# A change to a kernel

A Trainium2 kernel in raw Bass. Each change is traced through the code before it is run; then its result is given, and at the end why.

## The inputs

From the reference program:

~~~python
kernel_name = 'mk_xattn_ffn_d2_seqx_r2_98ad44'
~~~

The reference program's inputs, by name, type and shape:

~~~text
x: float32 [4, 1024, 512]
ctx_1024: float32 [4, 64, 512]
mask_BxS2_bf1: bool [4, 64]
L0_ffn_rhs: float32 [512, 512]
L1_xattn_Wq: float32 [512, 1024]
L1_xattn_Wk: float32 [512, 1024]
L1_xattn_Wv: float32 [512, 1024]
L1_xattn_Wo: float32 [1024, 512]
L1_xattn_inv_temp: float32 [16]
L1_ffn_router_w: float32 [2, 8, 512]
L1_ffn_router_b: float32 [2, 8]
L1_ffn_expert_w: float32 [2, 8, 512, 512]
L1_ffn_expert_b: float32 [2, 8, 512]
~~~

## The kernel

This version passes the check below. Parts that the changes do not touch are left out, as marked.

~~~python
import concourse.bass as bass
from concourse import mybir
from contextlib import ExitStack
P = 128
BATCH, SEQ, D = 4, 1024, 512
KV = 64
HEADS, DH = 16, 64
TOPK = 32
EXPERTS, LAYERS, CHOICES = 8, 2, 2
TOKENS = BATCH * SEQ
TILES = TOKENS // P
TPB = SEQ // P
DC = D // P
PAIRS = HEADS // 2
G = 2
GROUPS = TILES // G
GPB = GROUPS // BATCH
SLOTS = (CHOICES * TOKENS + EXPERTS * (P - 1)) // P
# ... lines 19 to 24 left out
TAKEN = -3.4e38
# ... lines 26 to 33 left out
AX = mybir.AxisListType
HELD = {}
def wait_for(eng, sem, count):
    eng.wait_ge(sem, count)
    if not isinstance(count, int):
        eng.sem_inc(HELD["waited"], 1)
def free_slot(eng, released, t, depth, per=1):
    if not isinstance(t, int) or t >= depth:
        wait_for(eng, released, (t - depth + 1) * per)
def pipeline(eng, count, stages, slots=2):
    first = min(lag for lag, _ in stages)
    last = max(lag for lag, _ in stages) + count
    cuts = {first, last}
    for lag, _ in stages:
        cuts |= {lag, lag + slots, lag + count}
    cuts = sorted(cuts)
    def window(w, place, live):
        for lag, stage in live:
            stage(w - lag, (place - lag) % slots)
    for a, b in zip(cuts, cuts[1:]):
        live = [(lag, stage) for lag, stage in stages if lag <= a < lag + count]
        looped = (b - a) // slots * slots if all(a - lag >= slots for lag, _ in live) else 0
        if looped >= 2 * slots:
            with eng.Fori(0, looped // slots) as body:
                for n in range(slots):
                    window(body * slots + (a + n), a + n, live)
            a += looped
        for w in range(a, b):
            window(w, w, live)
def build(nc, x, ctxT, ctx, mask, rhs, WqT, Wk, Wv, Wo, inv_temp, rwT, rb, ewT, eb, out):
    top = ExitStack()
    with top:
# ... lines 66 to 73 left out
            def sb(name, shape, dt=fp32):
                return stack.enter_context(nc.sbuf_tensor(name, shape, dt))
            def ps(name, shape, dt=fp32):
                return stack.enter_context(nc.psum_tensor(name, shape, dt))
            def sem(name):
                if not recycle:
                    return stack.enter_context(nc.semaphore(name))
                used.append(nc.alloc_semaphore(name))
                return used[-1]
            return stack, sb, ps, sem
        keep, sb, ps, sem = scope()
        top.enter_context(keep)
        X = sb("X", [P, TILES, D])
# ... lines 87 to 89 left out
        maskrow = sb("maskrow", [1, BATCH, HEADS // 2, KV], bf16)
# ... lines 91 to 96 left out
        with attention:
            KT = asb("KT", [P, PAIRS, BATCH * KV])
            VT = asb("VT", [P, PAIRS, BATCH * KV])
            kv_prep(nc, scope, KT, VT, ctxT, Wk, Wv, inv_temp)
            phase_a(nc, scope, X, x, ctxT, ctx, ident, mhalf)
            phase_b(nc, scope, X, rhs, identb, mhalf)
            phase_c(nc, scope, X, KT, VT, WqT, Wo, ident, mhalf, maskrow, onesrow)
        routing, rsb, _, _ = scope()
        with routing:
            R = Routing(rsb)
            W = rsb("expert_W", [P, EXPERTS, DC, D])
            for layer in range(LAYERS):
                route(nc, scope, R, layer, X, W, ident, mhalf, rwT, rb, ewT, hidden, made)
                experts(nc, scope, R, layer, W, ident, eb, hidden, made)
            combine(nc, scope, R, X, made, out)
def constants(nc, scope, ident, identb, mhalf, onesrow, maskrow, mask):
    stack, sb, ps, sem = scope()
    with stack:
        m8 = sb("m8", [1, BATCH, KV], u8)
# ... lines 116 to 134 left out
        def _(dve):
            dve.wait_ge(mask_in, 16)
            for n in range(HEADS // 2):
                dve.tensor_scalar(maskrow[0:1, :, n, :], m8[0:1, :, :], 1.0, -MASKED, ALU.subtract, ALU.mult)
def kv_prep(nc, scope, KT, VT, ctxT, Wk, Wv, inv_temp):
    stack, sb, ps, sem = scope()
    with stack:
        cT = sb("cT", [P, DC, BATCH * KV])
        wk = sb("wk", [P, DC, HEADS * DH])
        wv = sb("wv", [P, DC, HEADS * DH])
# ... lines 145 to 165 left out
        def _(pe):
# ... lines 167 to 169 left out
            for p in range(PAIRS):
                for w, acc, done, released in ((wk, pk, k_mm, k_out), (wv, pv, v_mm, v_out)):
                    free_slot(pe, released, p, 2)
                    for k in range(DC):
                        mm = pe.matmul(acc[:, p % 2, 0:BATCH * KV], w[:, k, p * P:(p + 1) * P], cT[:, k, :],
# ... lines 175 to 177 left out
        def _(act):
            act.wait_ge(it_done, 1)
            for p in range(PAIRS):
                act.wait_ge(k_mm, p + 1)
                act.activation(KT[:, p, :], pk[:, p % 2, 0:BATCH * KV], ACT.Identity,
                               scale=it8[:, p:p + 1]).then_inc(k_out, 1)
        @block.vector
        def _(dve):
            dve.wait_ge(it_in, 16)
            dve.tensor_scalar(it8[:, :], it[:, :], DH ** -0.5, None, ALU.mult).then_inc(it_done, 1)
            for p in range(PAIRS):
                dve.wait_ge(v_mm, p + 1)
                dve.tensor_copy(VT[:, p, :], pv[:, p % 2, 0:BATCH * KV]).then_inc(v_out, 1)
def rstd_steps(pool, rstd, nmr, mv, mhalf, chain, base, done):
    pool.tensor_scalar(rstd, mv[:, :, 1], LN_EPS, None, ALU.add).then_inc(chain, 1)
    pool.tensor_scalar(nmr, mv[:, :, 0], -1.0, None, ALU.mult).then_inc(chain, 1)
# ... lines 194 to 196 left out
    pool.tensor_tensor(nmr, nmr, rstd, ALU.mult).then_inc(done, 1)
def phase_a(nc, scope, X, x, ctxT, ctx, ident, mhalf):
    stack, sb, ps, sem = scope()
    with stack:
        DEEP = 4
        cT = sb("a_cT", [P, DC, BATCH * KV])
        cn = sb("a_cn", [KV, BATCH, D])
# ... lines 204 to 209 left out
        nmax = sb("a_nmax", [P, DEEP, G])
        probs = sb("a_probs", [P, DEEP, G, KV])
        Z = sb("a_Z", [P, DEEP, G])
        rZ = sb("a_rZ", [P, DEEP, G])
        pT = sb("a_pT", [KV, DEEP, G, P])
        psT = ps("a_psT", [P, G, DC, P])
        psS = ps("a_psS", [P, 2, 512])
# ... lines 217 to 228 left out
        nmax_done = sem("a_nmax_done")
# ... lines 230 to 237 left out
        S = psS[:, :, 0:G * KV].rearrange("p n (g s) -> p n g s", g=G)
        PT = psP[0:KV, :, 0:G * P].rearrange("p n (g s) -> p n g s", g=G)
        @block.sync
        def _(sp):
            sp.dma_start(cT[:, :, :], ctxT.rearrange("(k p) n -> p k n", p=P)).then_inc(c_in, 16)
            sp.dma_start(cn[:, :, :], ctx.rearrange("(b s) d -> s b d", b=BATCH)).then_inc(c_in, 16)
            def load(i, s):
                if not isinstance(i, int) or i >= DEEP:
                    wait_for(sp, x_in[s], (i // DEEP) * 16)
                sp.dma_start(X[:, bass.ds(i * G, G), :], xv[:, bass.ds(i * G, G), :]).then_inc(x_in[s], 16)
            pipeline(sp, GROUPS, [(0, load)], DEEP)
        @block.vector
        def _(dve):
            def stats(i, s):
                wait_for(dve, x_in[s], (i // DEEP + 1) * 16)
                free_slot(dve, rstd_done, i, DEEP)
                for g in range(G):
                    last = dve.bn_stats(bn[:, s, g, :], X[:, i * G + g, :])
# ... lines 256 to 260 left out
            def row_max(i, s):
                wait_for(dve, s_mm, i + 1)
                free_slot(dve, p_done, i, DEEP)
                dve.tensor_reduce(nmax[:, s, :], S[:, s % 2, :, :], AX.X, ALU.max, negate=True).then_inc(nmax_done, 1)
# ... lines 265 to 268 left out
            def residual(i, s):
                wait_for(dve, o_mm, i + 1)
                wait_for(dve, rZ_done, i + 1)
                for g in range(G):
                    xt = X[:, i * G + g, :]
                    last = dve.scalar_tensor_tensor(xt, psO[:, g, :], rZ[:, s, g:g + 1], xt, ALU.mult, ALU.add)
                last.then_inc(x_done, 1)
            pipeline(dve, GROUPS, [(4, row_max), (0, stats), (5, inverse), (6, residual)], DEEP)
        @block.gpsimd
        def _(pool):
            def rstds(i, s):
# ... lines 280 to 283 left out
            pipeline(pool, GROUPS, [(0, rstds)], DEEP)
        @block.scalar
        def _(act):
            def norm(i, s):
                wait_for(act, rstd_done, i + 1)
                free_slot(act, yT_mm, i, 2)
                for g in range(G):
                    last = act.activation(y[:, s % 2, g, :], X[:, i * G + g, :], ACT.Identity,
                                          bias=nmr[:, s, g:g + 1], scale=rstd[:, s, g:g + 1])
                last.then_inc(y_done, 1)
            def copy_yT(i, s):
                wait_for(act, yT_mm, i + 1)
                free_slot(act, s_mm, i, 2)
                act.activation(yT[:, s % 2, :, :, :], psT[:, :, :, :], ACT.Copy).then_inc(yT_done, 1)
            def exps(i, s):
                wait_for(act, nmax_done, i + 1)
                free_slot(act, pT_mm, i, DEEP)
                free_slot(act, rZ_done, i, DEEP)
                for g in range(G):
                    last = act.activation(probs[:, s, g, :], S[:, s % 2, g, :], ACT.Exp, bias=nmax[:, s, g:g + 1],
                                          accum_out=Z[:, s, g:g + 1])
                last.then_inc(p_done, 1)
            def copy_pT(i, s):
                wait_for(act, pT_mm, i + 1)
                free_slot(act, o_mm, i, DEEP)
                act.activation(pT[:, s, :, :], PT[:, s % 2, :, :], ACT.Copy).then_inc(pT_done, 1)
            pipeline(act, GROUPS, [(1, norm), (2, copy_yT), (4, exps), (5, copy_pT)], DEEP)
        @block.tensor
        def _(pe):
# ... lines 313 to 320 left out
            def scores(i, s):
                wait_for(pe, yT_done, i + 1)
                free_slot(pe, p_done, i, 2)
                for g in range(G):
                    for k in range(DC):
                        mm = pe.matmul(S[:, s % 2, g, :], yT[:, s % 2, g, k, :],
                                       cT[:, k, bass.ds((i // GPB) * KV, KV)], start=(k == 0), stop=(k == DC - 1))
# ... lines 328 to 340 left out
            pipeline(pe, GROUPS, [(2, transpose_y), (5, transpose_p), (6, values), (3, scores)], DEEP)
def phase_b(nc, scope, X, rhs, identb, mhalf):
    stack, sb, ps, sem = scope()
    with stack:
        DEEP = 4
# ... lines 346 to 357 left out
        scale = sb("b_scale", [P, 2 * DEEP, G])
# ... lines 359 to 388 left out
        def _(dve):
            dve.memset(minus_round[:, :], -ROUND).then_inc(w_chain, 1)
            dve.wait_ge(w_in, 16)
            dve.tensor_reduce(wabs[:, 0, :], w[:, :, :].rearrange("p k n -> p n k"), AX.X, ALU.max,
                              apply_absolute_value=True).then_inc(w_chain, 1)
            dve.wait_ge(wmax_done, 1)
            dve.tensor_scalar(wscale[:, :], wmax[:, :], 1e-12, 1.0 / INT8_MAX, ALU.max, ALU.mult).then_inc(w_chain, 1)
# ... lines 396 to 398 left out
            for k in range(DC):
                dve.tensor_tensor(w[:, k, :], w[:, k, :], winv[:, :], ALU.mult).then_inc(w_chain, 1)
# ... lines 401 to 406 left out
            def stats(i, s):
                free_slot(dve, rstd_done, i, DEEP)
                for g in range(G):
                    last = dve.bn_stats(bn[:, s, g, :], X[:, i * G + g, :])
# ... lines 411 to 415 left out
            def quantize(i, s):
                wait_for(dve, y_done, i + 1)
                dve.tensor_reduce(amax[:, s, :], y[:, s, :, :], AX.X, ALU.max,
                                  apply_absolute_value=True).then_inc(sc_chain, 1)
                wait_for(dve, sc_chain, i * 4 + 1)
                dve.tensor_scalar(scale[:, i % (2 * DEEP), :], amax[:, s, :], 1e-12, 1.0 / INT8_MAX, ALU.max,
                                  ALU.mult).then_inc(sc_chain, 1)
                wait_for(dve, sc_chain, i * 4 + 2)
                dve.reciprocal(inv[:, s, :], scale[:, i % (2 * DEEP), :]).then_inc(sc_chain, 1)
                wait_for(dve, sc_chain, i * 4 + 3)
                for g in range(G):
                    yt = y[:, s, g, :]
                    last = dve.tensor_scalar(yt, yt, inv[:, s, g:g + 1], INT8_MAX, ALU.mult, ALU.min)
                last.then_inc(sc_chain, 1)
                wait_for(dve, sc_chain, i * 4 + 4)
                dve.tensor_scalar(y[:, s, :, :], y[:, s, :, :], -INT8_MAX, ROUND, ALU.max,
                                  ALU.add).then_inc(v_done, 1)
            def rescale(i, s):
                wait_for(dve, o_mm, i + 1)
                free_slot(dve, x_done, i, 2)
                for g in range(G):
# ... lines 437 to 443 stand in the diff
            pool.partition_all_reduce(wmax[:, :], wabs[:, 0, :], P, bass.bass_isa.ReduceOp.max).then_inc(wmax_done, 1)
            def rstds(i, s):
                wait_for(pool, mv_done, i + 1)
                free_slot(pool, y_done, i, DEEP)
                rstd_steps(pool, rstd[:, s, :], nmr[:, s, :], mv[:, s, :, :], mhalf[:, 0:G],
                           chain, i * 3, rstd_done)
            def residual(i, s):
# ... lines 451 to 457 stand in the diff
                wait_for(act, rstd_done, i + 1)
                free_slot(act, q_done, i, DEEP)
                for g in range(G):
                    last = act.activation(y[:, s, g, :], X[:, i * G + g, :], ACT.Identity,
                                          bias=nmr[:, s, g:g + 1], scale=rstd[:, s, g:g + 1])
                last.then_inc(y_done, 1)
            def unround(i, s):
                wait_for(act, v_done, i + 1)
                free_slot(act, qT_mm, i, 2)
                act.activation(q[:, s % 2, :, :], y[:, s, :, :], ACT.Identity,
                               bias=minus_round[:, :]).then_inc(q_done, 1)
            def copy_qT(i, s):
                wait_for(act, qT_mm, i + 1)
                free_slot(act, o_mm, i, 2)
                act.activation(qT[:, s % 2, :, :, :], psT[:, s % 2, :, :, :], ACT.Copy).then_inc(qT_done, 1)
            act.wait_ge(w_chain, 1)
            pipeline(act, GROUPS, [(1, norm), (4, copy_qT), (3, unround)], DEEP)
        @block.tensor
        def _(pe):
# ... lines 477 to 481 left out
                    for k in range(DC):
                        mm = pe.transpose(psT[:, s % 2, g, k, :], q[:, s % 2, g, k * P:(k + 1) * P], identb[:, :])
                mm.then_inc(qT_mm, 1)
            def product(i, s):
                wait_for(pe, qT_done, i + 1)
                free_slot(pe, d_done, i, 2)
                for g in range(G):
                    for k in range(DC):
                        mm = pe.matmul(psO[:, s % 2, g, :], qT[:, s % 2, g, k, :], wq[:, k, :],
                                       start=(k == 0), stop=(k == DC - 1))
                mm.then_inc(o_mm, 1)
            pipeline(pe, GROUPS, [(4, transpose_q), (4, product)], DEEP)
# ... lines 494 to 499 stand in the diff
        KB = sb("c_KB", [P, 2, P])
        VB = sb("c_VB", [P, 2, P])
        wo = sb("c_wo", [P, 2, D])
        bn = sb("c_bn", [P, 2, 1, 6])
        mv = sb("c_mv", [P, 2, 1, 2])
        rstd = sb("c_rstd", [P, 2, 1])
        nmr = sb("c_nmr", [P, 2, 1])
# ... lines 507 to 515 stand in the diff
        den = sb("c_den", [P, HEADS])
        rden = sb("c_rden", [P, HEADS])
        aT = sb("c_aT", [P, PAIRS, P])
        psY = ps("c_psY", [P, DC, P])
        psS = ps("c_psS", [P, HEADS, KV])
        psA = ps("c_psA", [P, PAIRS, P])
        psO = ps("c_psO", [P, D])
        psM = ps("c_psM", [P, DC, P])
        psU = ps("c_psU", [P, D])
        wq_in = sem("c_wq_in")
        wo_in = sem("c_wo_in")
        blocks_zero = sem("c_blocks_zero")
        kb_done = sem("c_kb_done")
        vb_done = sem("c_vb_done")
        m_mm = sem("c_m_mm")
        m_done = sem("c_m_done")
        u_mm = sem("c_u_mm")
        u_done = sem("c_u_done")
        bn_done = sem("c_bn_done")
        mv_done = sem("c_mv_done")
        chain = sem("c_chain")
        rstd_done = sem("c_rstd_done")
        y_done = sem("c_y_done")
        yT_mm = sem("c_yT_mm")
# ... lines 540 to 547 stand in the diff
        den_done = sem("c_den_done")
        rden_done = sem("c_rden_done")
        a_done = sem("c_a_done")
        aT_mm = sem("c_aT_mm")
        aT_done = sem("c_aT_done")
        o_mm = sem("c_o_mm")
# ... lines 554 to 561 stand in the diff
            def load_wq(u, s):
                free_slot(sp, m_mm, u, 2)
                sp.dma_start(wq[:, s, :], WqT[bass.ds((u % PAIRS) * P, P), :]).then_inc(wq_in, 16)
                wait_for(sp, wq_in, (u + 1) * 16)
            def load_wo(u, s):
                free_slot(sp, u_mm, u, 2)
                sp.dma_start(wo[:, s, :], Wo[bass.ds((u % PAIRS) * P, P), :]).then_inc(wo_in, 16)
                wait_for(sp, wo_in, (u + 1) * 16)
            pipeline(sp, PREPS, [(-8, load_wq), (-5, load_wo)])
        @block.vector
        def _(dve):
            def stats(t, s):
                free_slot(dve, rstd_done, t, 2)
                dve.bn_stats(bn[:, s, 0, :], X[:, t, :]).then_inc(bn_done, 1)
                wait_for(dve, bn_done, t + 1)
                dve.bn_aggr(mv[:, s, 0, :], bn[:, s, 0, :]).then_inc(mv_done, 1)
            def residual(t, s):
# ... lines 579 to 615 stand in the diff
            def rstds(t, s):
                wait_for(pool, mv_done, t + 1)
# ... lines 618 to 627 stand in the diff
                pool.tensor_scalar(den[:, :], Z[:, :], NORM_EPS, None, ALU.mult).then_inc(den_chain, 1)
                wait_for(pool, den_chain, t + 1)
                pool.tensor_tensor(den[:, :], den[:, :], kept[:, :], ALU.add).then_inc(den_done, 1)
            def normalize(t, s):
                wait_for(pool, rden_done, t + 1)
                e = E[:, s, :, :]
# ... lines 634 to 640 stand in the diff
                wait_for(act, rstd_done, t + 1)
                free_slot(act, yT_mm, t, 1)
                act.activation(y[:, :], X[:, t, :], ACT.Identity, bias=nmr[:, s, :],
                               scale=rstd[:, s, :]).then_inc(y_done, 1)
            def copy_yT(t, s):
                wait_for(act, yT_mm, t + 1)
                free_slot(act, s_mm, t, 2)
                act.activation(yT[:, s, :, :], psY[:, :, :], ACT.Copy).then_inc(yT_done, 1)
            def copy_M(u, s):
                wait_for(act, m_mm, u + 1)
                act.activation(M[:, (u // PAIRS) % 2, :, bass.ds((u % PAIRS) * P, P)], psM[:, :, :],
                               ACT.Copy).then_inc(m_done, 1)
            def copy_U(u, s):
# ... lines 654 to 664 stand in the diff
                wait_for(act, aT_mm, t + 1)
                free_slot(act, o_mm, t, 1)
                act.activation(aT[:, :, :], psA[:, :, :], ACT.Copy).then_inc(aT_done, 1)
# ... lines 668 to 673 stand in the diff
                for h in range(2):
                    at = slice(h * DH, (h + 1) * DH)
                    last = act.activation(B[at, s, at], T[at, u % PAIRS, bass.ds((u // PAIRS) * KV, KV)],
                                          ACT.Copy)
                last.then_inc(done, 1)
            def spread_K(u, s):
                spread(u, s, KT, KB, m_mm, kb_done)
            def spread_V(u, s):
                spread(u, s, VT, VB, u_mm, vb_done)
            act.wait_ge(blocks_zero, 2)
            pipeline(act, TILES, [(5, copy_aT), (-8, spread_K), (-5, spread_V), (1, norm), (3, exps), (2, copy_S),
                                  (1, copy_yT), (-7, copy_M), (-4, copy_U)])
        @block.tensor
        def _(pe):
            def scores(t, s):
# ... lines 689 to 691 left out
                for n in range(2):
                    half = psS[:, n * HALF:(n + 1) * HALF, :]
# ... lines 694 to 717 left out
            def transpose_a(t, s):
                wait_for(pe, a_done, t + 1)
                free_slot(pe, aT_done, t, 1)
                a = E[:, s, :, :].rearrange("p h s -> p (h s)")
# ... lines 722 to 732 left out
            pipeline(pe, TILES, [(5, transpose_a), (2, scores), (5, values), (1, transpose_y), (-7, make_M),
                                 (-4, make_U)])
class Routing:
    def __init__(self, sb):
# ... lines 737 to 739 left out
        self.eid = sb("r_eid", [P, EXPERTS])
        self.follows = sb("r_follows", [P, EXPERTS, TILES])
        self.token = sb("r_token", [P, TILES])
        self.lane = sb("r_lane", [P, P], fp16)
        self.first = sb("r_first", [P, SLOTS], fp16)
        self.pos = sb("r_pos", [P, TILES, CHOICES], u32)
        self.tokens = sb("r_tokens", [P, SLOTS], u32)
        self.expert_of = sb("r_expert_of", [1, SLOTS], i32)
def gather_rows(pool, done, R, t, s, idx, picked, rows, made):
    pool.tensor_copy(idx[:, s, :, :], R.pos[:, bass.ds(t * G, G), :]).then_inc(picked, 1)
    wait_for(pool, picked, t + 1)
    for g in range(G):
        for c in range(CHOICES):
            pool.indirect_dma_start(rows[:, s, g, c, :], None, made,
                                    bass.IndirectOffsetOnAxis(ap=idx[:, s, g, c:c + 1], axis=0)).then_inc(done[s], 16)
def route(nc, scope, R, layer, X, W, ident, mhalf, rwT, rb, ewT, hidden, made):
    stack, sb, ps, sem = scope(recycle=True)
    with stack:
        L = f"r{layer}_"
        DEEP = 4
        PICKS = TILES * CHOICES
        CHUNK = 8
        CHUNKS = PICKS // CHUNK
        rw = sb(L + "rw", [P, DC, EXPERTS])
        rbr = sb(L + "rbr", [1, EXPERTS])
        rows = sb(L + "rows", [P, DEEP, G, CHOICES, D])
        h = rows[:, :, :, 0, :]
        hT = sb(L + "hT", [P, 2, G, DC, P])
        logits = sb(L + "logits", [P, TILES, EXPERTS])
        best = sb(L + "best", [P, TILES, 8])
        which = sb(L + "which", [P, TILES, 8], u32)
        whichf = sb(L + "whichf", [P, TILES, CHOICES])
        hot = sb(L + "hot", [P, TILES, CHOICES, EXPERTS])
        chosen = sb(L + "chosen", [P, TILES, EXPERTS], bf16)
        perm = sb(L + "perm", [P, EXPERTS, TILES])
        upto = sb(L + "upto", [P, EXPERTS, TILES])
        row = sb(L + "row", [P, TILES, EXPERTS])
        n_pad = sb(L + "n_pad", [P, EXPERTS], i32)
        n_cut = sb(L + "n_cut", [P, EXPERTS], i32)
        filled = sb(L + "filled", [P, EXPERTS])
        one = sb(L + "one", [P, EXPERTS])
        ends = sb(L + "ends", [P, EXPERTS])
        starts = sb(L + "starts", [P, EXPERTS])
        past = sb(L + "past", [1, SLOTS, EXPERTS])
        npast = sb(L + "npast", [1, SLOTS])
        rowf = sb(L + "rowf", [P, PICKS])
        lane_i = sb(L + "lane_i", [P, PICKS], u32)
        lane_f = sb(L + "lane_f", [P, PICKS])
        tile_f = sb(L + "tile_f", [P, PICKS])
        lane_hot = sb(L + "lane_hot", [P, 2, CHUNK, P], fp16)
        slot_tok = sb(L + "slot_tok", [P, 2, CHUNK, SLOTS], fp16)
        psT = ps(L + "psT", [P, 2, G, DC, P])
        psL = ps(L + "psL", [P, 512])
        psR = ps(L + "psR", [P, 512])
        psN = ps(L + "psN", [P, 512])
# ... lines 795 to 801 stand in the diff
        hT_done = sem(L + "hT_done")
        l_mm = sem(L + "l_mm")
        top = sem(L + "top")
# ... lines 805 to 810 stand in the diff
        RW = psR[:, 0:TILES * EXPERTS].rearrange("p (t e) -> p t e", t=TILES)
        NT = psN[:, 0:TILES * EXPERTS].rearrange("p (t e) -> p t e", t=TILES)
        if layer == 0:
            bn = sb(L + "bn", [P, DEEP, G, 6])
            mv = sb(L + "mv", [P, DEEP, G, 2])
            rstd = sb(L + "rstd", [P, DEEP, G])
            nmr = sb(L + "nmr", [P, DEEP, G])
            bn_done = sem(L + "bn_done")
            mv_done = sem(L + "mv_done")
            chain = sem(L + "rstd_chain")
            rstd_done = sem(L + "rstd_done")
        else:
            idx = sb(L + "idx", [P, DEEP, G, CHOICES], u32)
            picked = sem(L + "picked")
            rows_in = [sem(L + f"rows_in{n}") for n in range(DEEP)]
        block = stack.enter_context(nc.Block())
        hv = hidden.rearrange("(t p) d -> p t d", p=P)
        def free_rows(eng, i, s):
            free_slot(eng, hT_mm, i, DEEP)
            if not isinstance(i, int) or i >= DEEP:
                wait_for(eng, h_out[s], (i // DEEP) * 16)
        @block.sync
        def _(sp):
            sp.dma_start(rw[:, :, :], rwT[layer].rearrange("(k p) e -> p k e", p=P)).then_inc(w_in, 16)
            sp.dma_start(rbr[:, :], rb[layer:layer + 1, :]).then_inc(w_in, 16)
# ... lines 836 to 848 stand in the diff
                free_slot(dve, rstd_done, i, DEEP)
                for g in range(G):
                    last = dve.bn_stats(bn[:, s, g, :], X[:, i * G + g, :])
                last.then_inc(bn_done, 1)
                wait_for(dve, bn_done, i + 1)
                for g in range(G):
                    last = dve.bn_aggr(mv[:, s, g, :], bn[:, s, g, :])
                last.then_inc(mv_done, 1)
            def add_outputs(i, s):
                wait_for(dve, rows_in[s], (i // DEEP + 1) * (G * CHOICES * 16))
                dve.tensor_tensor(h[:, s, :, :], rows[:, s, :, 0, :], rows[:, s, :, 1, :], ALU.add).then_inc(h_done, 1)
            def spread(values, shape, axis):
                return values.unsqueeze(axis).to_broadcast(shape)
            dve.memset(one[:, :], 1.0).then_inc(c, 1)
            pipeline(dve, GROUPS, [(0, stats if layer == 0 else add_outputs)], DEEP)
            dve.wait_ge(l_mm, GROUPS)
            dve.tensor_copy(logits[:, :, :], LG).then_inc(top, 1)
            dve.wait_ge(top, 1)
            for t in range(TILES):
                last = dve.max(best[:, t, :], logits[:, t, :])
            last.then_inc(top, 1)
            dve.wait_ge(top, 2)
            for t in range(TILES):
                last = dve.max_index(which[:, t, :], best[:, t, :], logits[:, t, :])
            last.then_inc(top, 1)
            dve.wait_ge(top, 3)
            dve.tensor_copy(whichf[:, :, :], which[:, :, 0:CHOICES]).then_inc(top, 1)
            dve.wait_ge(top, 4)
            shape = [P, PICKS, EXPERTS]
            dve.tensor_tensor(hot[:, :, :, :].rearrange("p t c e -> p (t c) e"), spread(R.eid[:, :], shape, 1),
                              spread(whichf[:, :, :].rearrange("p t c -> p (t c)"), shape, 2),
                              ALU.is_equal).then_inc(top, 1)
            dve.wait_ge(top, 5)
# ... lines 882 to 885 left out
            dve.tensor_tensor_scan(upto[:, :, :].rearrange("p e t -> p (e t)"),
                                   R.follows[:, :, :].rearrange("p e t -> p (e t)"),
                                   perm[:, :, :].rearrange("p e t -> p (e t)"), 0.0, ALU.mult, ALU.add).then_inc(c, 1)
            dve.wait_ge(c, 3)
            dve.tensor_scalar(n_pad[:, :], upto[:, :, TILES - 1], float(P - 1), None, ALU.add).then_inc(c, 1)
            dve.tensor_tensor(perm[:, :, :], upto[:, :, :], perm[:, :, :], ALU.subtract).then_inc(c, 1)
# ... lines 892 to 896 left out
            dve.tensor_tensor_scan(ends[:, :], one[:, :], filled[:, :], 0.0, ALU.mult, ALU.add).then_inc(c, 1)
            dve.wait_ge(c, 8)
            dve.tensor_tensor(starts[:, :], ends[:, :], filled[:, :], ALU.subtract).then_inc(c, 1)
            shape = [1, SLOTS, EXPERTS]
            dve.tensor_tensor(past[:, :, :], spread(ends[0:1, :], shape, 1), spread(R.first[0:1, :], shape, 2),
                              ALU.is_le).then_inc(c, 1)
            dve.wait_ge(c, 9)
            dve.tensor_tensor(perm[:, :, :], perm[:, :, :], spread(starts[:, :], [P, EXPERTS, TILES], 2),
                              ALU.add).then_inc(c, 1)
            dve.wait_ge(c, 11)
            dve.tensor_tensor(row[:, :, :], RW, perm[:, :, :].rearrange("p e t -> p t e"), ALU.add).then_inc(c, 1)
            dve.wait_ge(c, 12)
            for n in range(CHOICES):
                dve.tensor_tensor(hot[:, :, n, :], hot[:, :, n, :], row[:, :, :], ALU.mult).then_inc(c, 1)
            dve.wait_ge(c, 12 + CHOICES)
            dve.tensor_reduce(rowf[:, :], hot[:, :, :, :].rearrange("p t c e -> p (t c) e"), AX.X, ALU.add).then_inc(c, 1)
            dve.wait_ge(c, 13 + CHOICES)
            dve.tensor_copy(R.pos[:, :, :].rearrange("p t c -> p (t c)"), rowf[:, :]).then_inc(c, 1)
            dve.wait_ge(c, 14 + CHOICES)
# ... lines 916 to 935 stand in the diff
        @block.gpsimd
        def _(pool):
            if layer == 0:
                pool.memset(R.ones[:, :], 1.0).then_inc(made_const, 1)
                pool.memset(R.ones1[:, :], 1.0)
                pool.memset(R.follows[:, :, :], 1.0).then_inc(made_const, 1)
                for out, step, size, base, lane in ((R.eid, 1, EXPERTS, 0, 0), (R.token, P, TILES, -TOKEN_ZERO, 1),
                                                    (R.lane, 1, P, 0, 0), (R.first, P, SLOTS, 0, 0)):
                    pool.iota(out[:, :], [[step, size]], base=base, channel_multiplier=lane,
                              allow_small_or_imprecise_dtypes=True).then_inc(made_const, 1)
                pool.wait_ge(made_const, 6)
                pool.affine_select(out=R.tri[:, :], in_=R.ones[:, :], compare_op=ALU.is_gt, fill=0.0, base=0,
                                   pattern=[[1, P]], channel_multiplier=-1).then_inc(made_const, 1)
                pool.memset(R.follows[:, :, 0:1], 0.0).then_inc(made_const, 1)
            def rstds(i, s):
                wait_for(pool, mv_done, i + 1)
                free_slot(pool, h_done, i, DEEP)
                rstd_steps(pool, rstd[:, s, :], nmr[:, s, :], mv[:, s, :, :], mhalf[:, 0:G], chain, i * 3, rstd_done)
            def fetch(i, s):
# ... lines 955 to 960 stand in the diff
                wait_for(act, rstd_done, i + 1)
                free_rows(act, i, s)
                for g in range(G):
                    last = act.activation(h[:, s, g, :], X[:, i * G + g, :], ACT.Identity,
                                          bias=nmr[:, s, g:g + 1], scale=rstd[:, s, g:g + 1])
                last.then_inc(h_done, 1)
            def copy_hT(i, s):
                wait_for(act, hT_mm, i + 1)
                free_slot(act, l_mm, i, 2)
                act.activation(hT[:, s % 2, :, :, :], psT[:, s % 2, :, :, :], ACT.Copy).then_inc(hT_done, 1)
            pipeline(act, GROUPS, [(1, norm), (2, copy_hT)] if layer == 0 else [(0, copy_hT)], DEEP)
        @block.tensor
        def _(pe):
            pe.wait_ge(w_in, 32)
            if layer == 0:
# ... lines 976 to 982 left out
                mm.then_inc(hT_mm, 1)
            def logit(i, s):
                wait_for(pe, hT_done, i + 1)
                for g in range(G):
                    at = psL[:, bass.ds((i * G + g) * EXPERTS, EXPERTS)]
                    pe.matmul(at, R.ones1[:, :], rbr[:, :], start=True, stop=False)
                    for k in range(DC):
                        mm = pe.matmul(at, hT[:, s % 2, g, k, :], rw[:, k, :], start=False, stop=(k == DC - 1))
                mm.then_inc(l_mm, 1)
            pipeline(pe, GROUPS, [(0, transpose_h), (1, logit)], DEEP)
            pe.wait_ge(chosen_done, 1)
            marks = chosen[:, :, :].rearrange("p t e -> p (t e)")
            pe.matmul(psR[:, 0:TILES * EXPERTS], R.tri[:, :], marks, start=True, stop=True)
# ... lines 996 to 1001 stand in the diff
                mm.then_inc(i_mm, 1)
def experts(nc, scope, R, layer, W, ident, eb, hidden, made):
    stack, sb, ps, sem = scope(recycle=True)
    with stack:
        L = f"e{layer}_"
        DEEP = 4
        bias = sb(L + "bias", [P, EXPERTS, D])
        idx = sb(L + "idx", [P, DEEP], u32)
        rows = sb(L + "rows", [P, DEEP, D])
        rT = sb(L + "rT", [P, 2, DC, P])
        y = sb(L + "y", [P, DEEP, D])
        psT = ps(L + "psT", [P, 2, DC, P])
        psO = ps(L + "psO", [P, 2, D])
# ... lines 1015 to 1024 left out
        def _(sp):
            sp.dma_start(bias[:, :, :], eb[layer:layer + 1, :, :].to_broadcast([P, EXPERTS, D])).then_inc(bias_in, 16)
            slot = made.rearrange("(t p) d -> t p d", p=P)
            def store(t, s):
                wait_for(sp, y_done, t + 1)
                sp.dma_start(slot[bass.ds(t, 1), :, :].rearrange("o p d -> (o p) d"), y[:, s, :]).then_inc(y_out[s], 16)
            pipeline(sp, SLOTS, [(0, store)], DEEP)
# ... lines 1032 to 1034 left out
        def _(dve):
            dve.wait_ge(bias_in, 16)
            def add_bias(t, s):
                e = dve.value_load(R.expert_of[0:1, bass.ds(t, 1)], min_val=0, max_val=EXPERTS - 1)
                wait_for(dve, o_mm, t + 1)
                if not isinstance(t, int) or t >= DEEP:
                    wait_for(dve, y_out[s], (t // DEEP) * 16)
                dve.tensor_tensor(y[:, s, :], psO[:, s % 2, :], bias[:, bass.ds(e, 1), :].rearrange("p o d -> p (o d)"),
                                  ALU.add).then_inc(y_done, 1)
            pipeline(dve, SLOTS, [(0, add_bias)], DEEP)
        @block.gpsimd
        def _(pool):
            def fetch(t, s):
                free_slot(pool, rT_mm, t, DEEP)
                pool.tensor_copy(idx[:, s:s + 1], R.tokens[:, bass.ds(t, 1)]).then_inc(picked, 1)
                wait_for(pool, picked, t + 1)
                pool.indirect_dma_start(rows[:, s, :], None, hidden,
                                        bass.IndirectOffsetOnAxis(ap=idx[:, s:s + 1], axis=0)).then_inc(rows_in[s], 16)
            pipeline(pool, SLOTS, [(0, fetch)], DEEP)
        @block.scalar
        def _(act):
            def copy_rT(t, s):
                wait_for(act, rT_mm, t + 1)
                free_slot(act, o_mm, t, 2)
                act.activation(rT[:, s % 2, :, :], psT[:, s % 2, :, :], ACT.Copy).then_inc(rT_done, 1)
            pipeline(act, SLOTS, [(0, copy_rT)], DEEP)
        @block.tensor
        def _(pe):
# ... lines 1063 to 1068 left out
            def product(t, s):
                e = pe.value_load(R.expert_of[0:1, bass.ds(t, 1)], min_val=0, max_val=EXPERTS - 1)
                wait_for(pe, rT_done, t + 1)
                free_slot(pe, y_done, t, 2)
                for k in range(DC):
                    mm = pe.matmul(psO[:, s % 2, :], rT[:, s % 2, k, :],
                                   W[:, bass.ds(e, 1), k, :].rearrange("p o d -> p (o d)"),
                                   start=(k == 0), stop=(k == DC - 1))
                mm.then_inc(o_mm, 1)
            pipeline(pe, SLOTS, [(0, transpose_rows), (1, product)], DEEP)
def combine(nc, scope, R, X, made, out):
    stack, sb, ps, sem = scope()
    with stack:
        DEEP = 4
        idx = sb("o_idx", [P, DEEP, G, CHOICES], u32)
        rows = sb("o_rows", [P, DEEP, G, CHOICES, D])
# ... lines 1085 to 1092 left out
        def _(pool):
            def fetch(i, s):
                if not isinstance(i, int) or i >= DEEP:
                    wait_for(pool, y_out[s], (i // DEEP) * 16)
                gather_rows(pool, rows_in, R, i, s, idx, picked, rows, made)
            pipeline(pool, GROUPS, [(0, fetch)], DEEP)
        @block.vector
        def _(dve):
            def add(i, s):
                wait_for(dve, rows_in[s], (i // DEEP + 1) * (G * CHOICES * 16))
# ... lines 1103 to 1105 left out
                dve.tensor_tensor(y, y, X[:, bass.ds(i * G, G), :], ALU.add).then_inc(y_done, 1)
            pipeline(dve, GROUPS, [(0, add)], DEEP)
        @block.sync
        def _(sp):
            def store(i, s):
                wait_for(sp, y_done, i + 1)
                sp.dma_start(ov[:, bass.ds(i * G, G), :], rows[:, s, :, 0, :]).then_inc(y_out[s], 16)
            pipeline(sp, GROUPS, [(0, store)], DEEP)
            for n in range(DEEP):
                sp.wait_ge(y_out[n], GROUPS // DEEP * 16)
def kernel(x, ctx_1024, mask_BxS2_bf1, L0_ffn_rhs, L1_xattn_Wq, L1_xattn_Wk, L1_xattn_Wv, L1_xattn_Wo,
# ... lines 1117 to 1120 left out
    ctx = np.asarray(ctx_1024).reshape(BATCH * KV, D)
    laid = {
# ... lines 1123 to 1134 left out
        "ewT": np.asarray(L1_ffn_expert_w).transpose(0, 1, 3, 2),
# ... lines 1136 to 1147 left out
~~~

## The check

Each version is built for the chip and then run in the instruction-level simulator with its race detector on. The run must end, and the outputs must be finite and agree with the reference within bounds. A version can fail by a data race, a semaphore race, a deadlock, NaN or inf, wrong values, a read of memory that it has not written, or a refusal by the build. The simulator fills memory that was never written with NaN and refuses most reads of bytes that still belong to an earlier tile. The race detector takes semaphore waits and drains, with what follows from them, as order. Queue order serves between TensorE's matmuls and transposes, except in the row-tile case below; on another engine it does not order a compute instruction's write after an earlier compute instruction's read, whatever the distance. It also counts as data races, when nothing orders them, two engines on one PSUM bank and 32-partition quadrant, reads included; two matmuls from different row tiles of one tiling mode into one bank and quadrant; and two Pool instructions in which different Q7 cores both read or both write the same 16 partitions, the cores being counted from each operand's start partition. A wait on an engine's compute instruction covers its earlier compute instructions. Most reads of SBUF or PSUM bytes last written under another tensor's name are refused, padding included.

## Change 1, to the kernel above

~~~diff
--- before.py
+++ after.py
@@ -437,7 +437,7 @@
                     last = dve.scalar_tensor_tensor(delta[:, s % 2, g, :], psO[:, s % 2, g, :],
                                                     scale[:, i % (2 * DEEP), g:g + 1], wscale[:, :], ALU.mult, ALU.mult)
                 last.then_inc(d_done, 1)
-            pipeline(dve, GROUPS, [(5, rescale), (2, quantize), (0, stats)], DEEP)
+            pipeline(dve, GROUPS, [(0, stats), (5, rescale), (2, quantize)], DEEP)
         @block.gpsimd
         def _(pool):
             pool.wait_ge(w_chain, 2)
@@ -451,7 +451,7 @@
                 wait_for(pool, d_done, i + 1)
                 xt = X[:, bass.ds(i * G, G), :]
                 pool.tensor_tensor(xt, delta[:, s % 2, :, :], xt, ALU.add).then_inc(x_done, 1)
-            pipeline(pool, GROUPS, [(0, rstds), (6, residual)], DEEP)
+            pipeline(pool, GROUPS, [(6, residual), (0, rstds)], DEEP)
         @block.scalar
         def _(act):
             def norm(i, s):
@@ -494,6 +494,7 @@
 def phase_c(nc, scope, X, KT, VT, WqT, Wo, ident, mhalf, maskrow, onesrow):
     stack, sb, ps, sem = scope()
     with stack:
+        HK = KV // 2
         M = sb("c_M", [P, 2, DC, HEADS * KV])
         U = sb("c_U", [P, 2, PAIRS, D])
         wq = sb("c_wq", [P, 2, D])
@@ -507,9 +508,11 @@
         y = sb("c_y", [P, D])
         yT = sb("c_yT", [P, 2, DC, P])
         S = sb("c_S", [P, 2, HEADS, KV])
-        W = sb("c_W", [P, HEADS, KV])
-        top8 = sb("c_top8", [P, 4, HEADS, 8])
-        nmax = sb("c_nmax", [P, HEADS])
+        SN = sb("c_SN", [P, HEADS, HK])
+        W = sb("c_W", [P, 2, HEADS, HK])
+        top = sb("c_top", [P, 2, HEADS, HK // 2 + 1])
+        cut = sb("c_cut", [P, HEADS, HK // 2 + 1])
+        least = sb("c_least", [P, HEADS])
         E = sb("c_E", [P, 2, HEADS, KV])
         Z = sb("c_Z", [P, HEADS])
         kept = sb("c_kept", [P, HEADS])
@@ -540,8 +543,8 @@
         yT_done = sem("c_yT_done")
         s_mm = sem("c_s_mm")
         s_done = sem("c_s_done")
+        pads_done = sem("c_pads_done")
         topk = sem("c_topk")
-        nmax_done = sem("c_nmax_done")
         e_done = sem("c_e_done")
         kept_done = sem("c_kept_done")
         den_chain = sem("c_den_chain")
@@ -554,8 +557,7 @@
         x_done = sem("c_x_done")
         block = stack.enter_context(nc.Block())
         HALF = HEADS // 2
-        ROUNDS = TOPK // 8
-        STEPS = 2 * (2 * ROUNDS - 1)
+        STEPS = 10
         PREPS = BATCH * PAIRS
         @block.sync
         def _(sp):
@@ -579,37 +581,44 @@
                 wait_for(dve, o_mm, t + 1)
                 dve.tensor_tensor(X[:, t, :], psO[:, :], X[:, t, :], ALU.add).then_inc(x_done, 1)
             def select(t, s):
+                first = t * STEPS
                 wait_for(dve, s_done, t + 1)
-                free_slot(dve, nmax_done, t, 1)
-                for r in range(ROUNDS):
-                    if r:
+                free_slot(dve, e_done, t, 1)
+                low, neg_high = S[:, s, :, 0:HK], SN[:, :, :]
+                dve.scalar_tensor_tensor(W[:, 0, :, :], low, -1.0, neg_high, ALU.mult, ALU.min).then_inc(topk, 1)
+                dve.scalar_tensor_tensor(W[:, 1, :, :], neg_high, -1.0, low, ALU.mult, ALU.min).then_inc(topk, 1)
+                for step in range(3):
+                    for n in range(2):
+                        wait_for(dve, topk, first + 2 * step + n + 1)
                         for h in range(HEADS):
-                            if h % HALF == 0:
-                                wait_for(dve, topk, t * STEPS + 4 * r - 3 + h // HALF)
-                            last = dve.match_replace(W[:, h, :], top8[:, r - 1, h, :],
-                                                     (S[:, s, h, :] if r == 1 else W[:, h, :]), TAKEN)
-                            if h % HALF == HALF - 1:
-                                last.then_inc(topk, 1)
-                    for h in range(HEADS):
-                        if r and h % HALF == 0:
-                            wait_for(dve, topk, t * STEPS + 4 * r - 1 + h // HALF)
-                        last = dve.max(top8[:, r, h, :], (W[:, h, :] if r else S[:, s, h, :]))
-                        if h % HALF == HALF - 1:
-                            last.then_inc(topk, 1)
+                            at = n + 8 * (step // 2)
+                            eight = top[:, n, h, at:at + 8]
+                            if step == 1:
+                                last = dve.match_replace(W[:, n, h, :], eight, W[:, n, h, :], TAKEN)
+                            else:
+                                last = dve.max(eight, W[:, n, h, :])
+                        last.then_inc(topk, 1)
+                wait_for(dve, topk, first + 8)
+                dve.scalar_tensor_tensor(cut[:, :, :], top[:, 0, :, :], -1.0, top[:, 1, :, :], ALU.mult,
+                                         ALU.min).then_inc(topk, 1)
+                wait_for(dve, topk, first + 9)
+                dve.tensor_reduce(least[:, :], cut[:, :, :], AX.X, ALU.max).then_inc(topk, 1)
             def keep_top(t, s):
                 wait_for(dve, e_done, t + 1)
+                wait_for(dve, topk, (t + 1) * STEPS)
                 free_slot(dve, den_done, t, 1)
                 for h in range(HEADS):
-                    if h % HALF == 0:
-                        wait_for(dve, topk, t * STEPS + STEPS - 1 + h // HALF)
                     e = E[:, s, h, :]
-                    last = dve.scalar_tensor_tensor(e, S[:, s, h, :], top8[:, ROUNDS - 1, h, 7:8], e,
+                    last = dve.scalar_tensor_tensor(e, S[:, s, h, :], least[:, h:h + 1], e,
                                                     ALU.is_ge, ALU.mult, accum_out=kept[:, h:h + 1])
                 last.then_inc(kept_done, 1)
             def inverse(t, s):
                 wait_for(dve, den_done, t + 1)
                 free_slot(dve, a_done, t, 1)
                 dve.reciprocal(rden[:, :], den[:, :]).then_inc(rden_done, 1)
+            dve.memset(top[:, 0, :, HK // 2:], TAKEN).then_inc(pads_done, 1)
+            dve.memset(top[:, 1, :, 0:1], -TAKEN).then_inc(pads_done, 1)
+            dve.wait_ge(pads_done, 2)
             pipeline(dve, TILES, [(0, stats), (3, select), (4, inverse), (6, residual), (3, keep_top)])
         @block.gpsimd
         def _(pool):
@@ -618,10 +627,6 @@
                 free_slot(pool, y_done, t, 2)
                 rstd_steps(pool, rstd[:, s, :], nmr[:, s, :], mv[:, s, :, :], mhalf[:, 0:1],
                            chain, t * 3, rstd_done)
-            def negate_max(t, s):
-                wait_for(pool, topk, t * STEPS + 2)
-                free_slot(pool, e_done, t, 1)
-                pool.tensor_scalar(nmax[:, :], top8[:, 0, :, 0], -1.0, None, ALU.mult).then_inc(nmax_done, 1)
             def denominator(t, s):
                 wait_for(pool, kept_done, t + 1)
                 free_slot(pool, rden_done, t, 1)
@@ -634,7 +639,7 @@
                 pool.tensor_tensor(e, e, rden[:, :].unsqueeze(2).to_broadcast([P, HEADS, KV]), ALU.mult).then_inc(a_done, 1)
             pool.memset(KB[:, :, :], 0.0).then_inc(blocks_zero, 1)
             pool.memset(VB[:, :, :], 0.0).then_inc(blocks_zero, 1)
-            pipeline(pool, TILES, [(0, rstds), (3, negate_max), (4, normalize), (3, denominator)])
+            pipeline(pool, TILES, [(0, rstds), (4, normalize), (3, denominator)])
         @block.scalar
         def _(act):
             def norm(t, s):
@@ -654,11 +659,11 @@
                 wait_for(act, u_mm, u + 1)
                 act.activation(U[:, (u // PAIRS) % 2, u % PAIRS, :], psU[:, :], ACT.Copy).then_inc(u_done, 1)
             def exps(t, s):
-                wait_for(act, nmax_done, t + 1)
+                wait_for(act, topk, t * STEPS + 3)
                 free_slot(act, den_done, t, 1)
                 free_slot(act, aT_mm, t, 2)
                 for h in range(HEADS):
-                    last = act.activation(E[:, s, h, :], S[:, s, h, :], ACT.Exp, bias=nmax[:, h:h + 1],
+                    last = act.activation(E[:, s, h, :], S[:, s, h, :], ACT.Exp, bias=top[:, 0, h, 0:1],
                                           accum_out=Z[:, h:h + 1])
                 last.then_inc(e_done, 1)
             def copy_aT(t, s):
@@ -668,6 +673,9 @@
             def copy_S(t, s):
                 wait_for(act, s_mm, t + 1)
                 free_slot(act, kept_done, t, 2)
+                if not isinstance(t, int) or t >= 1:
+                    wait_for(act, topk, t * STEPS - 8)
+                act.activation(SN[:, :, :], psS[:, :, HK:], ACT.Copy, scale=-1.0)
                 act.activation(S[:, s, :, :], psS[:, :, :], ACT.Copy).then_inc(s_done, 1)
             def spread(u, s, T, B, used, done):
                 free_slot(act, used, u, 2)
@@ -795,7 +803,7 @@
         psI = ps(L + "psI", [P, 512])
         made_const = sem(L + "const")
         w_in = sem(L + "w_in")
-        W_in = [sem(L + f"W_in{e}") for e in range(EXPERTS)]
+        W_in = sem(L + "W_in")
         h_done = sem(L + "h_done")
         h_out = [sem(L + f"h_out{n}") for n in range(DEEP)]
         hT_mm = sem(L + "hT_mm")
@@ -805,6 +813,8 @@
         chosen_done = sem(L + "chosen_done")
         n_mm = sem(L + "n_mm")
         c = sem(L + "chain")
+        lane_ready = sem(L + "lane_ready")
+        lane_done = sem(L + "lane_done")
         slot_done = sem(L + "slot_done")
         i_mm = sem(L + "i_mm")
         LG = psL[:, 0:TILES * EXPERTS].rearrange("p (t e) -> p t e", t=TILES)
@@ -836,13 +846,15 @@
             def store_h(i, s):
                 wait_for(sp, h_done, i + 1)
                 sp.dma_start(hv[:, bass.ds(i * G, G), :], h[:, s, :, :]).then_inc(h_out[s], 16)
-            for e in range(EXPERTS):
-                sp.dma_start(W[:, e, :, :], ewT[layer, e].rearrange("(k p) n -> p k n", p=P)).then_inc(W_in[e], 16)
-            pipeline(sp, GROUPS, [(0, store_h)], DEEP)
+            def load_W(i, s):
+                if s % 2 == 0:
+                    e = i // 2
+                    sp.dma_start(W[:, bass.ds(e, 1), :, :],
+                                 ewT[layer][bass.ds(e, 1), :, :].rearrange("e (k p) n -> p e k n", p=P)).then_inc(W_in, 16)
+            pipeline(sp, GROUPS, [(0, store_h), (0, load_W)], DEEP)
             for n in range(DEEP):
                 sp.wait_ge(h_out[n], GROUPS // DEEP * 16)
-            for e in range(EXPERTS):
-                sp.wait_ge(W_in[e], 16)
+            sp.wait_ge(W_in, EXPERTS * 16)
         @block.vector
         def _(dve):
             def stats(i, s):
@@ -916,20 +928,19 @@
             dve.tensor_scalar(lane_i[:, :], R.pos[:, :, :].rearrange("p t c -> p (t c)"), P - 1, None,
                               ALU.bitwise_and).then_inc(c, 1)
             dve.wait_ge(c, 15 + CHOICES)
-            dve.tensor_copy(lane_f[:, :], lane_i[:, :]).then_inc(c, 1)
+            dve.tensor_copy(lane_f[:, :], lane_i[:, :]).then_inc(lane_ready, 1)
+            dve.wait_ge(lane_ready, 1)
+            dve.tensor_tensor(tile_f[:, :], rowf[:, :], lane_f[:, :], ALU.subtract).then_inc(c, 1)
             dve.wait_ge(c, 16 + CHOICES)
-            dve.tensor_tensor(tile_f[:, :], rowf[:, :], lane_f[:, :], ALU.subtract).then_inc(c, 1)
-            dve.wait_ge(c, 17 + CHOICES)
             for n in range(CHUNKS):
                 free_slot(dve, i_mm, n, 2)
                 for i in range(CHUNK):
                     at = n * CHUNK + i
-                    dve.tensor_scalar(lane_hot[:, n % 2, i, :], R.lane[:, :], lane_f[:, at:at + 1], None, ALU.is_equal)
                     last = dve.tensor_scalar(slot_tok[:, n % 2, i, :], R.first[:, :], tile_f[:, at:at + 1],
                                              R.token[:, at // CHOICES:at // CHOICES + 1], ALU.is_equal, ALU.mult)
                 last.then_inc(slot_done, 1)
             dve.tensor_reduce(npast[:, :], past[:, :, :], AX.X, ALU.add).then_inc(c, 1)
-            dve.wait_ge(c, 18 + CHOICES)
+            dve.wait_ge(c, 17 + CHOICES)
             dve.tensor_scalar(R.expert_of[:, :], npast[:, :], float(EXPERTS - 1), None, ALU.min)
             dve.wait_ge(i_mm, CHUNKS)
             dve.tensor_scalar(R.tokens[:, :], psI[:, 0:SLOTS], float(TOKEN_ZERO), None, ALU.add)
@@ -955,6 +966,14 @@
                 free_rows(pool, i, s)
                 gather_rows(pool, rows_in, R, i, s, idx, picked, rows, made)
             pipeline(pool, GROUPS, [(0, rstds if layer == 0 else fetch)], DEEP)
+            pool.wait_ge(lane_ready, 1)
+            for n in range(CHUNKS):
+                free_slot(pool, i_mm, n, 2)
+                for i in range(CHUNK):
+                    at = n * CHUNK + i
+                    last = pool.tensor_scalar(lane_hot[:, n % 2, i, :], R.lane[:, :], lane_f[:, at:at + 1], None,
+                                              ALU.is_equal)
+                last.then_inc(lane_done, 1)
         @block.scalar
         def _(act):
             def norm(i, s):
@@ -996,6 +1015,7 @@
             pe.matmul(psN[:, 0:TILES * EXPERTS], R.ones[:, :], marks, start=True, stop=True).then_inc(n_mm, 1)
             for n in range(CHUNKS):
                 pe.wait_ge(slot_done, n + 1)
+                pe.wait_ge(lane_done, n + 1)
                 for i in range(CHUNK):
                     mm = pe.matmul(psI[:, 0:SLOTS], lane_hot[:, n % 2, i, :], slot_tok[:, n % 2, i, :],
                                    start=(n == 0 and i == 0), stop=(n == CHUNKS - 1 and i == CHUNK - 1))
~~~

### Trace

1. Hunks in order.
   - Phase B: stage order on Vector and Pool.
   - Phase C buffers: `SN`, two-part `W`, `top` [P,2,16,17], `cut` and `least` replace `top8` and `nmax`; `pads_done` replaces `nmax_done`; `STEPS = 10`.
   - `select` and `keep_top` are rewritten and the pad memsets are new; `negate_max` goes.
   - `exps` takes its bias from `top[:, 0, h, 0:1]`; `copy_S` also writes `SN`.
   - `route`: one `W_in`, with the weight loads moved into the pipeline; `lane_ready` and `lane_done` are new; the `c` counts shift; Pool builds `lane_hot`; PE waits `lane_done`.

2. Phase B: can the new order block? Pool window w first runs residual(w-6), which needs rescale(w-6) from Vector window w-1. In that window quantize(w-3) needs norm(w-3), hence rstds(w-3) from Pool window w-3. Rescale(w-6) comes ahead of it and needs product(w-6) from PE window w-2. Rescale(i) needs x_done for residual(i-2), Pool window i+4, while it runs in Vector window i+5. Every edge points to an earlier window. Stats(i) still waits `rstd_done` before reusing `bn` and `mv`, and `delta` keeps `d_done` and `x_done`.

3. Phase C counts, by hand. In `select(0)` first = 0. The two scalar_tensor_tensor bring topk to 1 and 2. Step 0: n=0 waits 1 and gives 3; n=1 waits 2 and gives 4. Step 1 (match_replace): waits 3, gives 5; waits 4, gives 6. Step 2: waits 5, gives 7; waits 6, gives 8. `cut` waits 8 and gives 9; `least` waits 9 and gives 10. At t=5 the values run 51 to 60, and at t=31 from 311 to 320. `keep_top` waits (t+1)*10. All increments come from Vector in queue order, so each value names one instruction.

4. Indices. at = n + 8*(step//2): n=0 writes 0:8 then 8:16, n=1 writes 1:9 then 9:17. The width is 17. Index 16 of part 0 and index 0 of part 1 are never written by `max`. Are they NaN at `cut`? The memsets `top[:, 0, :, HK // 2:]` and `top[:, 1, :, 0:1]` fill them, and `dve.wait_ge(pads_done, 2)` stands before the pipeline.

5. Is the threshold right? With L and H the halves, SN = -H, W0 = min(-L,-H) = -max(L,H), and W1 = min(H,L). Part 0 lists the 16 smallest pair maxima negated, part 1 the 16 largest pair minima. The 32nd largest is the maximum over k of min(M_(k+1), m_k), where k minima are kept. Each kept minimum brings its partner, so k is at most 16. At k=0 the pad +3.4e38 leaves M_1; at k=16 the negated pad leaves m_16, which has 32 elements at or above it. `least` is therefore the 32nd value, and negation is exact, so `is_ge` selects what the old `top8` entry selected.

6. Reuse. `SN` has one slot: copy_S(t) waits t*10-8, at t=1 value 2, which is both reads of `SN` in select(0). `S` keeps the `kept_done` wait. `W` and `top` at t: keep_top(t-1) already waited t*10 on Vector, and `free_slot(dve, e_done, t, 1)` closes the bias read by exps(t-1). `least` at t against keep_top(t-1): Vector's wait on first+9 covers its earlier instructions. exps(t) reads `S` written on ACT; topk t*10+3 follows from Vector's wait on `s_done`.

7. Does the new wait in copy_S close a cycle? ACT window t+2 already runs exps(t-1) first, waiting (t-1)*10+3, which is larger than (t-1)*10+2. Nothing stronger is added. Select(t-1) itself needs copy_S(t-1) and exps(t-2) from ACT window t+1. The opening trips skip the wait at t=0.

8. Legality and space. ACT reads `psS[:, :, HK:]`, the two banks the next instruction also reads; `s_done` on the second covers the first. The Trainium skill's ScalarE page has ACTIVATE computing func(scale*in+bias), so Copy with -1.0 negates. `W` stays 4096 bytes; the rest grows by about 3.2 KiB over printed phase C tensors near 187 KiB, with some lines left out, against about 208 KiB usable by the Trainium skill's SBUF page.

9. The bias: does exp stay finite? `top[:, 0, h, 0]` is the largest of -max(L,H), that is minus the smallest pair maximum, where the old bias was minus the global maximum. The exponent is now S - M_1, which can be positive. For ordinary layer-normalised scores the spread is modest. The shift cancels, since `den` is Z*NORM_EPS plus `kept`, both scaled alike. If a batch masks both key j and key j+32, M_1 falls to the mask level, exp overflows to inf and the normalisation gives NaN. `MASKED` and the drawn mask are not printed. This stays a possible fault, dependent on the input.

10. `route` weights. GROUPS=16 with 4 slots: windows 0..3 unrolled, then three trips of four. s is a Python integer; even s gives i = 0, 2, 4, ..., 14 and e = 0..7, eight loads. The only wait is `EXPERTS * 16` = 128, the sum of all, so no partial count is trusted. Source and destination are both [P,1,4,512], with partitions in dim 0. The Sync engine waits for 128 before the block ends, before `experts` reads `W`.

11. The `c` chain. lane_i ends at 15+CHOICES; lane_f now raises `lane_ready`, on which Vector waits before tile_f; tile_f gives 16+CHOICES and npast 17+CHOICES, both waited on as such.

12. Pool and `lane_hot`. `pool.wait_ge(lane_ready, 1)` orders lane_f. `R.lane` came from Pool's iota, under `made_const` 6, which counts two memsets and four iotas. Slots: at n=2 `free_slot` waits i_mm 1, the matmuls of chunk 0; PE waits slot_done and lane_done at n+1. All operands are in SBUF and start at partition 0. Vector's prior work does not wait on Pool's later loop, so no cycle arises.

13. Weighing. Order, counts, indices and the selection identity close. The riskiest new access is the `SN` overwrite, closed by `wait_for(act, topk, t * STEPS - 8)`. The open risk is the weaker exp shift, which would show as inf or NaN only if a batch masks both keys of a pair. The forecast is a pass, with that reservation.

Verdict before the run: it passes the check (chance of passing: 68 in 100).

### Result

The version produced NaN or inf.

~~~text
NonfiniteError: dt.float32@c_S_set+512:[[2048, 128], [1, 64]]_acted has 3 nonfinite elements, 0.03662109375%
~~~

## Trying a fix

Step 9 found it: the shift is too weak. Offset 512 is `S` slot 0, head 8, where Exp overflowed in 3 of 8192 elements. `maskrow` is shared by all heads, so spread scores fit better than step 9's masked pair. The shift must be the row maximum.

~~~diff
--- before.py
+++ after.py
@@ -514,4 +514,5 @@
         cut = sb("c_cut", [P, HEADS, HK // 2 + 1])
         least = sb("c_least", [P, HEADS])
+        nmax = sb("c_nmax", [P, HEADS])
         E = sb("c_E", [P, 2, HEADS, KV])
         Z = sb("c_Z", [P, HEADS])
@@ -546,4 +547,5 @@
         pads_done = sem("c_pads_done")
         topk = sem("c_topk")
+        nmax_done = sem("c_nmax_done")
         e_done = sem("c_e_done")
         kept_done = sem("c_kept_done")
@@ -586,4 +588,5 @@
                 free_slot(dve, e_done, t, 1)
                 low, neg_high = S[:, s, :, 0:HK], SN[:, :, :]
+                dve.tensor_reduce(nmax[:, :], S[:, s, :, :], AX.X, ALU.max, negate=True).then_inc(nmax_done, 1)
                 dve.scalar_tensor_tensor(W[:, 0, :, :], low, -1.0, neg_high, ALU.mult, ALU.min).then_inc(topk, 1)
                 dve.scalar_tensor_tensor(W[:, 1, :, :], neg_high, -1.0, low, ALU.mult, ALU.min).then_inc(topk, 1)
@@ -660,9 +663,9 @@
                 act.activation(U[:, (u // PAIRS) % 2, u % PAIRS, :], psU[:, :], ACT.Copy).then_inc(u_done, 1)
             def exps(t, s):
-                wait_for(act, topk, t * STEPS + 3)
+                wait_for(act, nmax_done, t + 1)
                 free_slot(act, den_done, t, 1)
                 free_slot(act, aT_mm, t, 2)
                 for h in range(HEADS):
-                    last = act.activation(E[:, s, h, :], S[:, s, h, :], ACT.Exp, bias=top[:, 0, h, 0:1],
+                    last = act.activation(E[:, s, h, :], S[:, s, h, :], ACT.Exp, bias=nmax[:, h:h + 1],
                                           accum_out=Z[:, h:h + 1])
                 last.then_inc(e_done, 1)
~~~

With the negated maximum of all 64 keys as bias, no exponent is positive. `nmax_done` follows Vector's wait on `s_done`, and `e_done` frees `nmax` before its next write. The `topk` counts stay, so `t * STEPS - 8` still protects `SN`. The cost is 64 bytes per partition and one semaphore. The new selection and the `route` changes may still hide a fault, though their counts close on paper. Chance of passing: 87 in 100.

The patched version passed the check.

The run confirms that the negated row maximum as bias cures the fault; the patched version was not run on a chip. The new selection and the `route` changes stay and pass with it, though no run tested them alone. What is given up is taking the bias from `top`: Vector does one more reduce. "The shift must be the row maximum" is too strong: a shift that keeps every exponent low enough, without making every kept term underflow, would do.

## Why change 1 failed

The deciding rule is arithmetic in the code: subtracting the row maximum bounds exp, and subtracting the smallest pair maximum does not. The 32nd largest score is never below the smallest pair maximum, so every kept score gets an exponent of zero or more. Before the change `negate_max` supplied the bound.

The Trainium skill's ScalarE page gives fp32 compute and says exp overflows far positive, so a chip would be expected to be harmed too (not run): inf enters `kept` and through it `den`, whose reciprocal is 0, and inf times 0 is NaN.

The trace in hindsight. Step 9 reached the right line and derived the right bias, then closed it with "For ordinary layer-normalised scores the spread is modest". No printed line bounds the scores: they pass through learned products and a scale made from `inv_temp`. The removed `negate_max` negated `top8[:, 0, :, 0]`, the row maximum. Comparing the two biases shows the guarantee gone.

Step 9 tied failure to a batch masking keys j and j+32. A large mask there would be expected to hit whole rows in head 0 first, not 3 elements of head 8. The patched version does not have that route either, since its bias is minus the maximum.

"The shift cancels" holds only while exp stays finite. Steps 3, 5 and 6 recount correctly. Step 2 is false where it says "Every edge points to an earlier window": in phase B `rstds(i)` on Pool waits for `stats(i)` in Vector's same window. For that edge its conclusion stands, since `stats` now comes first in that window and waits on another engine only for `rstd_done` of an earlier one. Step 13 is false where it says that inf or NaN would show "only if a batch masks both keys of a pair": a wide enough spread of unmasked scores is sufficient, so the fault was weighed too lightly.

To carry over. When a change to a softmax replaces the bias of `ACT.Exp`, work out which order statistic the new operand holds; if it is not minus the row maximum, or minus a value known to lie near or above it, nothing bounds the exponent unless something else bounds the scores. A value far above the maximum is no cure either, since every term can then underflow.
